# A change to a kernel

A Trainium2 kernel in raw Bass. Each change is traced through the code before it is run; then its result is given, and at the end why.

## The inputs

From the reference program:

~~~python
kernel_name = 'mk_gnn_preln_d2_gnn_r8_94fcc3'
~~~

The reference program's inputs, by name, type and shape:

~~~text
x: float32 [12500, 32]
src: int32 [200000]
dst: int32 [200000]
edge_attr_3: float32 [200000, 3]
edge_weight: float32 [200000]
L0_gnn_lift_W: float32 [8, 64, 32]
L0_gnn_lift_b: float32 [8, 32]
L0_gnn_proj_W: float32 [4, 64, 32]
L0_gnn_proj_b: float32 [4, 32]
L1_gnn_w1: float32 [1, 64]
L1_gnn_b1: float32 [64]
L1_gnn_w2: float32 [64, 384]
L1_gnn_b2: float32 [384]
~~~

## The kernel

This version passes the check below. Parts that the changes do not touch are left out, as marked.

~~~python
def build_gnn(nc, x, src, dst, edge_attr, edge_weight, lift_W, lift_b, proj_W, proj_b, w1, b1, w2, b2, out):
    from contextlib import ExitStack
    from math import pi, sqrt
    import concourse.bass as bass
    import concourse.mybir as mybir
    F32, I32, BF16, FP8 = mybir.dt.float32, mybir.dt.int32, mybir.dt.bfloat16, mybir.dt.float8e4
    ALU = mybir.AluOpType
    ACT = mybir.ActivationFunctionType
    AX = mybir.AxisListType.X
    N, D = x.shape
    E = src.shape[0]
    LANES = 128
# ... lines 13 to 25 left out
    CHUNKS, COLS_OF = 5, 5
    LANE_GROUPS = LANES // D
    UNIT_TILES = COLS_OF * LANE_GROUPS
    assert CHUNKS * UNIT_TILES == BLOCKS
    UNITS = CHUNKS * STEPS
# ... lines 31 to 36 left out
    SPILL_TURN, SPILL_BATCH, SPILL_RING = 72, 8, 2
# ... lines 38 to 52 left out
    QUAD = 4
# ... lines 54 to 56 left out
    ID_COLS = ID_CHUNKS * LANES
    QUAD_COLS = QUAD * BLOCKS
    PIECES = 10
    PIECE = SLOT_TILES // PIECES
    assert PIECE * PIECES == SLOT_TILES
    SRC_CHUNKS = -(-SLOT_TILES // LANES)
    assert SRC_CHUNKS == 16
    UNIT_COLS = UNIT_TILES * LANES
    RING = 5
    assert STEPS % RING == 0 and UNITS % 2 == 0
    PICK_BANKS = ((0, 3), (3, 5))
    PICK_COLS = COLS_OF * CAP
    HALF_TILES = UNIT_TILES // 2
    MARKED_BY_ACT = 8
    SPILL_PACE = 8
    SUMS_PER_BANK = 5
    SUM_BANKS = UNIT_TILES // SUMS_PER_BANK
    PARTS = 3
    BANK = 512
    PAIRS = BLOCKS_PADDED // 2
    GROUPS = PAIRS // 4
    ACC = BLOCKS_PADDED * D
    OUTS = -(-ACC // BANK)
    LIFTS, PROJS = lift_W.shape[0], proj_W.shape[0]
    LAYERS = LIFTS + PROJS
    assert RING + SPILL_PACE * (SPILL_BATCHES - 1) < UNITS
    HIDDEN, RADIAL = w2.shape
    assert 2 * HIDDEN == LANES
    U = 8
    PATHS = 3
    MIX_S, MIX_V = 4 * U * U, PATHS * U * U
    QUADS = UNIT_TILES // QUAD
    PAIR_QUADS = 2 * QUADS
    GROUP = 2 * QUAD
    GROUP_PAIRS = GROUP // 2
# ... lines 92 to 97 stand in the diff
    SPILL_PART = 24
    SPILL_PARTS = SPILL_TURN // SPILL_PART
    SPILL_QUADS = SPILL_PART // QUAD
    SPILL_GROUPS = SPILL_PART // GROUP
    MAIN_QUADS = UNITS * QUADS
    MAIN_GROUPS = MAIN_QUADS // 2
    assert SPILL_GROUPS == 3
    assert SPILL_BATCHES % 3 == 0 and SPILL_QUADS <= PAIR_QUADS
    EPS = 1e-5
    TINY_SQUARED = 1e-24
    norm0 = sqrt(4 * pi) / sqrt(2 * U)
    norm1 = sqrt(4 * pi) * sqrt(3.0) / sqrt(4 * U)
    y0 = 0.5 / sqrt(pi)
    c1 = sqrt(3.0 / (4.0 * pi))
    delta = 1.0 / sqrt(3.0)
    cross = 1.0 / sqrt(6.0)
    quad = 0.5 * sqrt(15.0 / pi) * sqrt(0.1) / 3.0
    table = nc.dram_tensor("table", [ROWS, D], F32).ap()
    feature_table = nc.dram_tensor("feature_table", [ROWS, D], F32).ap()
    slots = nc.dram_tensor("slots", [SLOT_ROWS, REC], F32).ap()
    block_ids = nc.dram_tensor("block_ids", [ID_COLS, EDGE_LANES], BF16).ap()
    marks = nc.dram_tensor("marks", [UNITS, LANES, 2 * UNIT_COLS // 4], I32).ap()
    src_rows = nc.dram_tensor("src_rows", [SRC_CHUNKS * LANES, LANES], BF16).ap()
    distances = nc.dram_tensor("distances", [SRC_CHUNKS * LANES, LANES], F32).ap()
    spill_distances = nc.dram_tensor("spill_distances", [SPILL_PART, LANES], F32).ap()
    half_offsets_dram = nc.dram_tensor("half_offsets_dram", [LANES * HALF_COLS], I32).ap()
    slot_tiles = slots[0:LIST_ROW, :].rearrange("(p t) w -> p t w", p=SLOTS)
    spill_records = slots[SPILL_ROW:TRASH_ROW, :].rearrange("(p t) w -> p t w", p=LANES)
    ctx = ExitStack()
    with ctx:
        def sb(name, shape, dt=F32):
            return ctx.enter_context(nc.sbuf_tensor(name, shape, dt))
        def sem(name):
            return ctx.enter_context(nc.semaphore(name))
        class Chain:
# ... lines 133 to 153 left out
        before = sb("before", [LANES, LANES])
# ... lines 155 to 157 left out
        ones_bf = sb("ones_bf", [LANES, LANES], BF16)
# ... lines 159 to 168 left out
        w2_in = sb("w2_in", [HIDDEN + 1, RADIAL])
        w2_mix = sb("w2_mix", [LANES, MIX_S + MIX_V])
# ... lines 171 to 206 left out
        carve.at = attr_at
# ... lines 208 to 212 left out
        carve.at = attr_at + 3 * EDGE_COLS
# ... lines 214 to 225 left out
        earlier = carve(2, QUAD * EDGE_LANES // 2).bitcast(BF16)[0:EDGE_LANES]
# ... lines 227 to 251 left out
        parts_words = carve(BLOCKS_PADDED * PARTS * D // 2)
        parts = parts_words.bitcast(BF16).rearrange("p (b c d) -> p b c d", c=PARTS, d=D)
# ... lines 254 to 258 left out
        message_words = carve(2 * UNIT_TILES * PARTS * D)
        message_parts = message_words.rearrange("p (k t c d) -> p k t c d", k=2, c=PARTS, d=D)
        message_halves = message_words.bitcast(BF16).rearrange("p (k t c d h) -> p k t c d h", k=2, c=PARTS, d=D, h=2)
        carve.at = messages_at
        spill_words = carve(SPILL_RING * SPILL_BATCH * 2 * PARTS * D)
        spill_parts = spill_words.rearrange("p (r t c h d) -> p r t c h d", r=SPILL_RING, t=SPILL_BATCH, c=PARTS, h=2)
        spill_tops = spill_words.bitcast(BF16).rearrange("p (r t c h d k) -> p r t c h d k", r=SPILL_RING, t=SPILL_BATCH,
                                                         c=PARTS, h=2, k=2)
        carve.at = max(carve.at, messages_at + 2 * UNIT_TILES * PARTS * D)
# ... lines 268 to 291 left out
        hidden = conv_space(2, QUAD // 2 * LANES)
        bias_bf = conv_space((MIX_S + MIX_V) // 2).bitcast(BF16)
# ... lines 294 to 300 left out
        edge_words = conv_space(3 * GROUP * PARTS * D)
        edge_parts = edge_words.rearrange("p (t c d) -> p t c d", c=PARTS, d=D)
        edge_halves = edge_words.bitcast(BF16).rearrange("p (t c d k) -> p t c d k", c=PARTS, d=D, k=2)
        far_words = conv_words[:, messages_at - loads_at - FAR_WORDS:messages_at - loads_at]
        far_rows = far_words.rearrange("p (s c) -> p s c", s=2)
        MARK_RING = QUADS
        lane_marks = message_words[:, 0:MARK_RING * QUAD * LANES // 2].bitcast(BF16).rearrange(
            "p (t n) -> p t n", n=LANES)
        lane_gaps = message_words[:, MARK_RING * QUAD * LANES // 2:(MARK_RING + 2) * QUAD * LANES // 2].bitcast(
            BF16).rearrange("p (t n) -> p t n", n=LANES)
        bias_at = (MARK_RING + 2) * QUAD * LANES // 2
        bias_words = message_words[HIDDEN:HIDDEN + 1, bias_at:bias_at + 2 * (MIX_S + MIX_V)].rearrange(
            "p (c n) -> p c n", c=2)
        bias_parts = message_words[HIDDEN:HIDDEN + 1, bias_at + 2 * (MIX_S + MIX_V):
                                   bias_at + 2 * (MIX_S + MIX_V) + PARTS * (MIX_S + MIX_V) // 2].bitcast(BF16).rearrange(
            "p (c n) -> p c n", c=PARTS)
        hg_words = hg.rearrange("p b d -> p (b d)")
        rec = hg_words[:, 0:2 * UNIT_TILES * REC].rearrange("p (s t w) -> p s t w", s=2, w=REC)
        gathered_rows = hg_words[:, 1024:1024 + 2 * UNIT_TILES * D].rearrange("p (s t d) -> p s t d", s=2, d=D)
        rec_tiles = rec.rearrange("p s t w -> p (s t) w")
        row_tiles = gathered_rows.rearrange("p s t d -> p (s t) d")
        spill_dist = hgT[0:SPILL_PART, 0, 0:LANES]
        assert 2 * UNIT_TILES * REC <= 1024 and SPILL_PART * LANES <= 2 * FAR_WORDS and bias_at + 4 * (MIX_S + MIX_V) <= 3840
        psum = ctx.enter_context(nc.psum_tensor("psum", [LANES, 8 * BANK], F32))
        def banks(first, n):
            return psum[:, first * BANK:(first + n) * BANK].rearrange("p (k c) -> p k c", k=n)
        ids_psum = banks(0, 4)
        same, looked_up = banks(0, 2)[0:EDGE_LANES], banks(2, 2)[0:EDGE_LANES]
        block_numbers = psum[:, 5 * BANK:5 * BANK + BLOCKS]
        lane_number = psum[0:BLOCKS, 5 * BANK + BLOCKS:5 * BANK + BLOCKS + 1]
        pair_counts = psum[0:BLOCKS, 4 * BANK:4 * BANK + QUAD_COLS]
        list_ranks = psum[:, 7 * BANK:7 * BANK + TURN]
        list_counts = psum[:, 7 * BANK + TURN:7 * BANK + 2 * TURN]
        list_totals = psum[:, 0:QUAD_COLS]
        list_within, list_added = banks(1, 2), banks(3, 2)
        src_psum, dist_psum = psum[:, 0:SRC_CHUNKS * LANES], psum[:, 4 * BANK:4 * BANK + SRC_CHUNKS * LANES]
        unit_sums, pair_picked = banks(0, SUM_BANKS), banks(4, 2)
        slots_of_unit = psum[:, 6 * BANK:6 * BANK + UNIT_TILES * D].rearrange("p (t d) -> p t d", d=D)
# ... lines 339 to 345 stand in the diff
        attr_loaded = sem("attr_loaded")
        pads_ready = sem("pads_ready")
        x_loaded = sem("x_loaded")
        params_loaded = sem("params_loaded")
        cleared = sem("cleared")
        constants_ready = sem("constants_ready")
        bf_ready = sem("bf_ready")
        empty_ready = sem("empty_ready")
        empties_stored = sem("empties_stored")
        lengths_squared = sem("lengths_squared")
        lengths_ready = sem("lengths_ready")
        blocks_ready = sem("blocks_ready")
        ids_psum_ready = sem("ids_psum_ready")
        ids_turned_ready = sem("ids_turned_ready")
        ids_stored = sem("ids_stored")
        ids_loaded = [sem(f"ids_loaded{s}") for s in range(2)]
        dst_turned_ready = sem("dst_turned_ready")
        columns_marked = sem("columns_marked")
        same_ready = sem("same_ready")
        earlier_ready = sem("earlier_ready")
        counts_ready = sem("counts_ready")
        counts_copied = sem("counts_copied")
        counts_added = sem("counts_added")
        looked_ready = sem("looked_ready")
        spilled_ready = sem("spilled_ready")
        spilled_counted = sem("spilled_counted")
        rows_staged = sem("rows_staged")
        recs_staged = sem("recs_staged")
        scatter_claimed = [sem(f"scatter_claimed{s}") for s in range(2)]
        scattered = [sem(f"scattered{s}") for s in range(2)]
        list_numbered = sem("list_numbered")
        list_claimed = [sem(f"list_claimed{s}") for s in range(2)]
        list_loaded = [sem(f"list_loaded{s}") for s in range(2)]
        list_marked = [sem(f"list_marked{s}") for s in range(2)]
        list_summed = sem("list_summed")
# ... lines 381 to 443 left out
        hidden_ready = sem("hidden_ready")
# ... lines 445 to 448 left out
        radial_used = sem("radial_used")
        messages_ready = sem("messages_ready")
        quad_added = sem("quad_added")
        sums_moved = sem("sums_moved")
        conv_load_claimed = sem("conv_load_claimed")
        conv_loaded = sem("conv_loaded")
        conv_claimed = sem("conv_claimed")
        spill_turned_ready = sem("spill_turned_ready")
# ... lines 457 to 464 left out
        def _(sp):
# ... lines 466 to 491 left out
            for lower in (0, HIDDEN):
                sp.dma_start(w1_col[lower:lower + HIDDEN, :], w1.rearrange("a q -> q a")).then_inc(params_loaded, 16)
                sp.dma_start(b1_col[lower:lower + HIDDEN, :], b1.rearrange("(q a) -> q a", a=1)).then_inc(params_loaded, 16)
            sp.dma_start(w2_in[0:HIDDEN, :], w2).then_inc(params_loaded, 16)
            sp.dma_start(w2_in[HIDDEN:HIDDEN + 1, :], b2.rearrange("(a q) -> a q", a=1)).then_inc(params_loaded, 16)
# ... lines 497 to 549 left out
            with sp.Fori(0, LAYERS, 1) as layer:
                def load_marks(j, q):
                    at = q if isinstance(j, int) else sp.snap(j * STEPS + q, min_val=0, max_val=UNITS - 1)
                    sp.wait_ge(unit_added, layer * UNITS + j * STEPS + q + 1)
                    for half, loaded in enumerate((picks_loaded, places_loaded)):
                        words = slice(half * UNIT_COLS // 4, (half + 1) * UNIT_COLS // 4)
# ... lines 556 to 565 left out
                with sp.Fori(1, CHUNKS, 1) as j:
# ... lines 567 to 575 left out
            for lower in (0, HIDDEN):
                sp.dma_start(bias_bf[lower:lower + PARTS, :], bias_parts).then_inc(weights_spread, 16)
            sp.dma_start(w2_mix[HIDDEN:2 * HIDDEN, :], w2_mix[0:HIDDEN, :]).then_inc(weights_spread, 16)
# ... lines 579 to 589 left out
        def _(pool):
# ... lines 591 to 682 left out
            with pool.Fori(0, turns, 1) as i:
                pool.wait_ge(spill_sums_added, i * SPILL_GROUPS + 2)
# ... lines 685 to 696 left out
        def _(dve):
# ... lines 698 to 701 left out
            for t in (zeros, xs, weights2):
                v.memset(t[tuple(slice(None) for _ in t.shape)], 0.0).then_inc(cleared, 1)
            for at, value in ((slice(0, 1), 0.0), (slice(1, 2), -1.0), (slice(2, 3), 0.0), (slice(3, 4), -1.0),
                              (slice(4, BLOCK_AT), 0.0), (slice(BLOCK_AT, REC), -1.0)):
# ... lines 706 to 709 left out
            v.tensor_copy(ones_bf[:, :], ones[:, :]).then_inc(bf_ready, 1)
# ... lines 711 to 729 left out
            v.engine_nop().then_inc(radial_used, 2)
            v.engine_nop().then_inc(sums_moved, 1)
# ... lines 732 to 869 left out
            def mark_list(p):
                return marks_of(list_marks[:, p, :, :], list_rec[:, p, :, BLOCK_AT], slice(0, TURN), LANES)
# ... lines 872 to 908 left out
            with dve.Fori(0, turns, 1) as i:
# ... lines 910 to 912 left out
                for q in range(2):
                    at = slice(q * QUAD, (q + 1) * QUAD)
# ... lines 915 to 944 left out
            for k in range(PIECES):
                at = slice(k * PIECE, (k + 1) * PIECE)
# ... lines 947 to 993 left out
            def weigh_unit(n, at, q):
                buf = q % 2
                halves = [slice(k * HALF_TILES, (k + 1) * HALF_TILES) for k in range(2)]
                row, left, least = (message_parts[:, buf, :, c, :] for c in range(PARTS))
                tops = [message_halves[:, buf, :, c, :, 1] for c in range(PARTS)]
# ... lines 999 to 1013 left out
            def join_chunk(j):
                to = hg[:, bass.ds(j * UNIT_TILES, UNIT_TILES), D:2 * D].rearrange(
                    "p (k t) d -> p k t d", t=SUMS_PER_BANK)
                for k in range(SUM_BANKS):
                    joined = v.tensor_reduce(
                        to[:, k, :, :], unit_sums[:, k, 0:SUMS_PER_BANK * PARTS * D].rearrange(
                            "p (t c d) -> p t d c", c=PARTS, d=D), AX, ALU.add)
                joined.then_inc(chunk_joined, 1)
            def weigh_spilled(turn):
                for k in range(SPILL_BATCHES):
                    nth = turn * SPILL_BATCHES + k
                    ring = slice((k % SPILL_RING) * SPILL_BATCH, (k % SPILL_RING + 1) * SPILL_BATCH)
                    at = slice(k * SPILL_BATCH, (k + 1) * SPILL_BATCH)
# ... lines 1027 to 1035 left out
                    row, left, least = (spill_parts[:, k % SPILL_RING, :, c, :, :] for c in range(PARTS))
                    tops = [spill_tops[:, k % SPILL_RING, :, c, :, :, 1] for c in range(PARTS)]
# ... lines 1038 to 1045 left out
                    v.tensor_tensor(spill_marks[:, ring, :],
# ... lines 1047 to 1082 left out
            for lift, first, layers in ((True, 0, LIFTS), (False, LIFTS, PROJS)):
                with dve.Fori(first, first + layers, 1) as layer:
# ... lines 1085 to 1096 left out
                    with dve.Fori(0, CHUNKS - 1, 1) as j:
# ... lines 1098 to 1101 left out
                    for q in range(1, STEPS):
                        weigh(CHUNKS - 1, q)
                    join(CHUNKS - 1)
# ... lines 1105 to 1108 left out
                    dve.wait_ge(chunk_joined, layer * CHUNKS + CHUNKS + 1)
# ... lines 1110 to 1116 left out
            v.memset(rec[:, :, :, 1:2], -1.0).then_inc(rec_cleared, 1)
            v.memset(rec[:, :, :, 2:REC], 0.0).then_inc(rec_cleared, 1)
            v.memset(gathered_rows, 0.0).then_inc(rec_cleared, 1)
            dve.wait_ge(params_loaded, 16 * (6 + 6))
            scal = w2_mix[0:HIDDEN + 1, 0:MIX_S].rearrange("q (u j) -> q u j", j=2 * U)
            vect = w2_mix[0:HIDDEN + 1, MIX_S:MIX_S + MIX_V].rearrange("q (u g j) -> q u g j", g=PATHS, j=U)
            paths = w2_in[:, 0:3 * U * U].rearrange("q (k u v) -> q k u v", k=3, v=U)
            path11 = w2_in[:, 3 * U * U:6 * U * U].rearrange("q (u v k) -> q u v k", v=U, k=3)
            for dst_ap, src_ap, factor in (
                    (scal[:, 0:U, 0:U], paths[:, 0], norm0 * y0),
                    (scal[:, 0:U, U:2 * U], paths[:, 1], norm0 * c1 * delta),
                    (scal[:, U:2 * U, 0:U], paths[:, 2], norm1 * c1 * delta),
                    (scal[:, U:2 * U, U:2 * U], path11[:, :, :, 2], norm1 * 3.0 * quad),
                    (vect[:, :, 1, :], path11[:, :, :, 0], norm1 * y0 * delta),
                    (vect[:, :, 2, :], path11[:, :, :, 1], norm1 * c1 * cross)):
                step(v.tensor_scalar(dst_ap, src_ap, factor, None, ALU.mult))
            step(v.scalar_tensor_tensor(vect[:, :, 1, :], path11[:, :, :, 2], -norm1 * quad, vect[:, :, 1, :],
                                        ALU.mult, ALU.add))
            step(v.tensor_tensor(scal[:, U:2 * U, U:2 * U], scal[:, U:2 * U, U:2 * U], vect[:, :, 1, :], ALU.add))
            v.tensor_tensor(vect[:, :, 0, :], vect[:, :, 1, :], vect[:, :, 2, :], ALU.add).then_inc(wide_ready, 1)
            bias = w2_mix[HIDDEN:HIDDEN + 1, :]
            tops = [t.bitcast(BF16).rearrange("p (n k) -> p n k", k=2)[:, :, 1] for t in
                    (bias, bias_words[:, 0, :], bias_words[:, 1, :])]
            dve.wait_ge(wide_ready, 2)
            v.tensor_copy(bias_parts[:, 0, :], tops[0]).then_inc(bias_split, 1)
            dve.wait_ge(bias_split, 1)
            v.tensor_tensor(bias_words[:, 0, :], bias, bias_parts[:, 0, :], ALU.subtract).then_inc(bias_split, 1)
            dve.wait_ge(bias_split, 2)
            v.tensor_copy(bias_parts[:, 1, :], tops[1]).then_inc(bias_split, 1)
            dve.wait_ge(bias_split, 3)
            v.tensor_tensor(bias_words[:, 1, :], bias_words[:, 0, :], bias_parts[:, 1, :], ALU.subtract
                            ).then_inc(bias_split, 1)
            dve.wait_ge(bias_split, 4)
            v.tensor_copy(bias_parts[:, 2, :], tops[2]).then_inc(bias_split, 1)
            conv_step, over_step = Chain(dve, "conv_steps"), Chain(dve, "over_steps")
# ... lines 1152 to 1160 stand in the diff
                vec = kind.row_of[:, g * GROUP:(g + 1) * GROUP, U:D].rearrange("p t (v k) -> p t v k", k=3)
                if kind is Main and g in (0, 2):
                    dve.wait_ge(rec_loaded[g // 2], 16 * i + 16)
                if kind is Over and g == 0:
                    dve.wait_ge(conv_loaded, 16 * i + 16)
                for q8 in (2 * g, 2 * g + 1):
                    dve.wait_ge(rows_gathered[q8], 16 * QUAD * i + 16 * QUAD * (kind.first_turn + 1))
                for f in range(3):
                    last = v.tensor_tensor(
                        framed[:, :, f * U:(f + 1) * U, :], vec,
                        frames_of(kind, g)[:, :, f:f + 1, :].to_broadcast([LANES, GROUP, U, 3]), ALU.mult)
                return kind.chain.mark(last)
            def inputs_of(g):
                return zs[:, BUFFER_OF[g] * GROUP:(BUFFER_OF[g] + 1) * GROUP, :, :]
            def project_sums(kind, g, framed_ready):
                kind.chain.after(framed_ready)
                return kind.chain.mark(v.tensor_reduce(
                    inputs_of(g)[:, :, 1:4, :].rearrange("p t f v -> p t (f v)"), framed[:, :, :, :], AX, ALU.add))
            def project_plus(kind, g, summed):
                z = inputs_of(g)
                kind.chain.after(summed)
                return kind.chain.mark(v.tensor_tensor(z[:, :, 4, :], z[:, :, 2, :], z[:, :, 3, :], ALU.add))
            def project_minus(kind, g, added):
                z = inputs_of(g)
# ... lines 1185 to 1191 stand in the diff
                                radial[:, bank, 0:MIX_S].rearrange("p t (u j) -> p t u j", j=2 * U),
                                z[:, :, 0:2, :].rearrange("p t (a f) v -> p t a (f v)", a=1).to_broadcast(
                                    [LANES, 2, 2 * U, 2 * U]), ALU.mult)
                v.tensor_tensor(prod_v[:, at, :, :].rearrange("p t (u g) j -> p t u (g j)", g=PATHS),
                                radial[:, bank, MIX_S:MIX_S + MIX_V].rearrange("p t (u j) -> p t u j", j=PATHS * U),
                                z[:, :, 2:5, :].rearrange("p t (a g) v -> p t a (g v)", a=1).to_broadcast(
                                    [LANES, 2, U, PATHS * U]), ALU.mult).then_inc(radial_used, 1)
            def group_step(kind, i, g, ahead):
                chain = kind.chain
                nth = i * kind.groups + g + kind.first_group
                nxt = (g + 1) % kind.groups
                parts_at = slice(BUFFER_OF[g] * GROUP, (BUFFER_OF[g] + 1) * GROUP)
                row, left, least = (edge_parts[:, parts_at, c, :] for c in range(PARTS))
                tops = [edge_halves[:, parts_at, c, :, 1] for c in range(PARTS)]
                dve.wait_ge(scalars_copied, nth + 1)
                multiply(kind, nth, g, 0)
                multiply(kind, nth, g, 1)
                if ahead:
                    framed_ready = project(kind, i + (g + 1) // kind.groups, nxt)
                multiply(kind, nth, g, 2)
                if ahead:
                    summed = project_sums(kind, nxt, framed_ready)
                multiply(kind, nth, g, 3)
                if ahead:
                    plus = project_plus(kind, nxt, summed)
                dve.wait_ge(radial_used, GROUP_PAIRS * nth + GROUP_PAIRS + 2)
                vectors = chain.mark(v.tensor_reduce(
                    sum_v[:, :, :, :].rearrange("p t u g -> p t (u g)"), prod_v[:, :, :, :], AX, ALU.add))
                if ahead:
                    minus = project_minus(kind, nxt, plus)
                if kind is Main:
                    dve.wait_ge(quad_added, nth + 1)
                scalars = chain.mark(v.tensor_reduce(row[:, :, 0:U], prod_s[:, :, 0:U, :], AX, ALU.add))
                v.tensor_reduce(coefs[:, :, :, 0], prod_s[:, :, U:2 * U, :], AX, ALU.add)
                chain.after(vectors)
# ... lines 1227 to 1248 left out
            def move_sums(j):
                dve.wait_ge(quad_added, j * (CHUNK_PAIRS * PAIR_GROUPS) + CHUNK_PAIRS * PAIR_GROUPS + 2)
                for k in range(2):
                    at = bass.ds(j * UNIT_TILES + k * SUM_BLOCKS, SUM_BLOCKS)
                    last = v.tensor_tensor(xs[:, at, :], xs[:, at, :],
                                           conv_sums[:, k, 0:SUM_BLOCKS * D].rearrange("p (b d) -> p b d", d=D), ALU.add)
                last.then_inc(sums_moved, 1)
            first_project(Main, 0)
            with dve.Fori(0, CHUNKS - 1, 1) as j:
                with dve.Fori(0, CHUNK_PAIRS, 1) as m:
                    i = j * CHUNK_PAIRS + m
                    token = conv_step.enter(i, PAIR_GROUPS * 10)
                    for g in range(PAIR_GROUPS):
                        group_step(Main, i, g, True)
                move_sums(j)
            conv_step.leave(token, (CHUNKS - 1) * CHUNK_PAIRS)
            with dve.Fori(0, CHUNK_PAIRS - 1, 1) as m:
                i = (CHUNKS - 1) * CHUNK_PAIRS + m
                token = conv_step.enter(m, PAIR_GROUPS * 10)
                for g in range(PAIR_GROUPS):
                    group_step(Main, i, g, True)
            conv_step.leave(token, CHUNK_PAIRS - 1)
            for g in range(PAIR_GROUPS):
                group_step(Main, UNIT_PAIRS - 1, g, g + 1 < PAIR_GROUPS)
            move_sums(CHUNKS - 1)
            half_regs = [dve.alloc_register(f"block_of_half{t}") for t in range(2 * GROUP)]
            xs_flat = xs[:, :, :].rearrange("p b d -> p (b d)")
            def add_halves(i, g):
                nth = i * SPILL_GROUPS + g
                dve.load(half_regs, half_offsets[0:1, bass.ds(i * (2 * SPILL_PART) + g * 2 * GROUP, 2 * GROUP)])
                dve.wait_ge(quad_added, nth + 1 + MAIN_GROUPS + 2)
                for t in range(2 * GROUP):
                    at = dve.snap(half_regs[t], min_val=0, max_val=(BLOCKS - 1) * D)
                    ins = v.tensor_tensor(xs_flat[:, bass.ds(at, D)], xs_flat[:, bass.ds(at, D)],
                                          half_sums[:, 2 * (g % 2) + t % 2, t // 2 * D:(t // 2 + 1) * D], ALU.add)
# ... lines 1284 to 1289 left out
            dve.wait_ge(sums_moved, CHUNKS + 1)
            with dve.Fori(0, turns, 1) as i:
                token = over_step.enter(i, 4 + (SPILL_GROUPS - 1) * 10 + 6 + SPILL_GROUPS * (2 * GROUP - 1))
                first_project(Over, i)
                for g in range(SPILL_GROUPS):
                    group_step(Over, i, g, g + 1 < SPILL_GROUPS)
                    if g:
                        dve.wait_ge(spill_sums_added, i * SPILL_GROUPS + g + 1)
                        add_halves(i, g - 1)
                dve.wait_ge(spill_sums_added, i * SPILL_GROUPS + SPILL_GROUPS + 1)
                add_halves(i, SPILL_GROUPS - 1)
                assert over_step.n == token[1], over_step.n
            dve.wait_ge(spill_sums_added, turns * SPILL_GROUPS + 2)
            v.memset(waited[:, 0:1], 0.0).then_inc(x_updated, 1)
        @block.scalar
        def _(act):
# ... lines 1306 to 1347 left out
            for lift, first, layers in ((True, 0, LIFTS), (False, LIFTS, PROJS)):
                with act.Fori(first, first + layers, 1) as layer:
                    act.wait_ge(h_ready, layer + 1)
                    a.activation(hg[:, :, 0:D], h, ACT.Copy).then_inc(h_copied, 1)
                    with act.Fori(0, CHUNKS, 1) as j:
                        for q in range(STEPS):
# ... lines 1354 to 1357 left out
                            for bank, (s0, s1) in enumerate(PICK_BANKS):
                                act.wait_ge(pair_gathered, 2 * n + bank + 1)
                                a.activation(to[:, s0:s1, :, :],
                                             pair_picked[:, bank, 0:(s1 - s0) * PICK_COLS].rearrange(
# ... lines 1362 to 1382 left out
            def load_far(i, half):
                for odd in range(2):
                    a.dma_start(far_rows[odd * HIDDEN:(odd + 1) * HIDDEN, half, :].rearrange("q (t n) -> q t n", n=LANES),
                                distances[bass.ds((2 * i + half) * UNIT_TILES, UNIT_TILES), :].rearrange(
                                    "(a t k) n -> k a t n", a=1, k=2)[odd].to_broadcast([HIDDEN, UNIT_TILES // 2, LANES])
                                ).then_inc(far_loaded[half], 16)
            def small_layer(nth, slot, far, first):
                if not first:
                    act.wait_ge(radial_ready, 2 * nth - 2)
                a.activation(hidden[:, slot, :], far, ACT.Relu, bias=b1_col[:, 0:1], scale=w1_col[:, 0:1]
                             ).then_inc(hidden_ready, 1)
            def main_small(i, q8):
                half, q = divmod(q8, QUADS)
# ... lines 1396 to 1412 left out
            def main_marks(i, q8):
                half, q = divmod(q8, QUADS)
# ... lines 1415 to 1417 left out
                mark_lanes(nth, q8, rec[:, half, q * QUAD:(q + 1) * QUAD, :],
                           isinstance(nth, int) and nth < MARK_RING, i * PAIR_GROUPS)
            def main_scalars(i, g):
                nth = i * PAIR_GROUPS + g
                for q8 in (2 * g, 2 * g + 1):
                    act.wait_ge(rows_gathered[q8], 16 * QUAD * i + 16 * QUAD)
                if not (isinstance(nth, int) and nth == 0):
                    act.wait_ge(radial_used, GROUP_PAIRS * nth - GROUP_PAIRS + 2)
                a.activation(zs[:, BUFFER_OF[g] * GROUP:(BUFFER_OF[g] + 1) * GROUP, 0, :],
                             row_tiles[:, g * GROUP:(g + 1) * GROUP, 0:U], ACT.Copy).then_inc(scalars_copied, 1)
            def pair_step(i, last):
                for q8 in range(PAIR_QUADS):
# ... lines 1430 to 1434 left out
                    if q8 % 2 == 0 and ahead > 2:
                        main_scalars(i + (q8 // 2 + 1) // PAIR_GROUPS, (q8 // 2 + 1) % PAIR_GROUPS)
                    if q8 % QUADS == QUADS - 1 and not last:
                        act.wait_ge(hidden_ready, i * PAIR_QUADS + q8 + 3)
# ... lines 1439 to 1450 left out
            act.wait_ge(sums_moved, CHUNKS + 1)
            with act.Fori(0, turns, 1) as i:
# ... lines 1453 to 1457 left out
                for odd in range(2):
                    a.dma_start(far_words[odd * HIDDEN:(odd + 1) * HIDDEN, 0:SPILL_PART // 2 * LANES].rearrange(
                        "q (t n) -> q t n", n=LANES),
                        spill_distances.rearrange("(a t k) n -> k a t n", a=1, k=2)[odd].to_broadcast(
                            [HIDDEN, SPILL_PART // 2, LANES])).then_inc(spill_far_loaded, 16)
# ... lines 1463 to 1465 left out
                def over_marks(q8):
                    mark_lanes(i * SPILL_QUADS + q8 + MAIN_QUADS, q8, spill_rec[:, q8 * QUAD:(q8 + 1) * QUAD, :], False,
                               i * SPILL_GROUPS + MAIN_GROUPS)
                def over_scalars(g):
                    nth = i * SPILL_GROUPS + g + MAIN_GROUPS
                    for q8 in (2 * g, 2 * g + 1):
                        act.wait_ge(rows_gathered[q8], 16 * QUAD * i + 16 * QUAD * (UNIT_PAIRS + 1))
                    act.wait_ge(radial_used, GROUP_PAIRS * nth - GROUP_PAIRS + 2)
# ... lines 1474 to 1488 left out
        def _(pe):
            mm = nc.tensor.matmul
            pe.wait_ge(bf_ready, 2)
            pe.wait_ge(cleared, 1)
            mm(pair_counts, zeros_bf[0:EDGE_LANES, 0:BLOCKS], zeros_bf[0:EDGE_LANES, 0:QUAD_COLS], start=True, stop=True)
# ... lines 1494 to 1501 left out
            def same_blocks(slot):
                for q in range(2):
                    for k in range(QUAD):
                        at = slice((q * QUAD + k) * EDGE_LANES, (q * QUAD + k + 1) * EDGE_LANES)
                        last = mm(same[:, q, k * EDGE_LANES:(k + 1) * EDGE_LANES], dst_turned[:, slot, at],
# ... lines 1507 to 1511 left out
            with pe.Fori(0, TURNS // 2, 1) as j:
                for s in range(2):
# ... lines 1514 to 1517 left out
                    for q in range(2):
                        for t in range(QUAD - 1):
                            last = mm(pair_counts[:, (t + 1) * BLOCKS:QUAD_COLS], dst_marks[:, s, q * QUAD + t, :],
# ... lines 1521 to 1524 left out
                        for t in range(QUAD):
                            k = q * QUAD + t
                            to = looked_up[:, q, t * BLOCKS:(t + 1) * BLOCKS]
                            mm(to, earlier[:, q, t * EDGE_LANES:(t + 1) * EDGE_LANES], src_marks[:, s, k, :],
                               start=True, stop=False)
                            last = mm(to, dst_turned[:, s, k * EDGE_LANES:(k + 1) * EDGE_LANES],
                                      counts_bf[:, q, t * BLOCKS:(t + 1) * BLOCKS], start=False, stop=True)
                        last.then_inc(looked_ready, 1)
                        for t in range(QUAD):
                            last = mm(pair_counts[:, 0:(t + 1) * BLOCKS], dst_marks[:, s, q * QUAD + t, :],
# ... lines 1535 to 1539 left out
                    mm(list_ranks, before_bf[0:EDGE_LANES, :], spilled_bf, start=True, stop=True)
                    mm(list_counts, ones_bf[0:EDGE_LANES, :], spilled_bf, start=True, stop=True
# ... lines 1542 to 1546 left out
            mm(list_totals, zeros_bf[:, 0:LANES], zeros_bf[:, 0:QUAD_COLS], start=True, stop=True)
            with pe.Fori(0, turns, 1) as i:
                pe.wait_ge(list_marked[0], i + 2)
                for q in range(2):
                    last = mm(list_totals, ones_bf[:, :], list_quad(0, q), start=False, stop=True, skip_group_check=True)
                last.then_inc(list_summed, 1)
            with pe.Fori(0, turns, 1) as i:
                pe.wait_ge(list_marked[1], i + 1)
                pe.wait_ge(list_placed, i + 1)
                for q in range(2):
                    mm(list_within[:, q, 0:QUAD_COLS], before_bf[:, :], list_quad(1, q), start=True, stop=True)
                    for t in range(1, QUAD):
                        mm(list_within[:, q, t * BLOCKS:QUAD_COLS], ones_bf[:, :], list_quad(1, q, 0, QUAD - t),
                           start=False, stop=True, skip_group_check=True)
                    for t in range(QUAD):
                        last = mm(list_added[:, q, 0:BLOCKS], ones_bf[:, :], list_quad(1, q, t, t + 1),
# ... lines 1563 to 1576 left out
            def gather(layer, n, q):
                cells = mark_ring[:, q % RING, 0, :].rearrange("p (c g l) -> p c g l", g=LANE_GROUPS, l=LANES)
                for bank, (s0, s1) in enumerate(PICK_BANKS):
                    for s in range(s0, s1):
                        for c in range(PARTS):
                            for g in range(LANE_GROUPS):
                                last = mm(pair_picked[D * g:D * (g + 1), bank, (s - s0) * PICK_COLS:(s - s0 + 1) * PICK_COLS],
                                          parts[:, q * SRC_PER_TILE + s, c, :], cells[:, :, g, CAP * s:CAP * (s + 1)],
                                          start=c == 0, stop=c == PARTS - 1)
                    last.then_inc(pair_gathered, 1)
            def loads_of(layer, j, q):
                return (layer * CHUNKS + j) * (STEPS // RING) + q // RING + 1
# ... lines 1589 to 1598 left out
            def clear_unit_sums(joined):
                pe.wait_ge(chunk_joined, joined + 1)
                for k in range(SUM_BANKS):
                    mm(unit_sums[:, k, 0:SUMS_PER_BANK * PARTS * D], zeros_bf[:, 0:LANES],
                       zeros_bf[:, 0:SUMS_PER_BANK * PARTS * D], start=True, stop=True)
            def add_unit(layer, j, n, q):
# ... lines 1605 to 1607 left out
                for t in range(UNIT_TILES):
                    to = (t % SUMS_PER_BANK) * PARTS * D
                    last = mm(unit_sums[:, t // SUMS_PER_BANK, to:to + PARTS * D],
# ... lines 1611 to 1614 left out
            def add_chunk(layer, j, more):
                first = (layer * CHUNKS + j) * STEPS
                for q in range(STEPS):
# ... lines 1618 to 1624 left out
                    if q == 1:
                        clear_unit_sums(layer * CHUNKS + j)
# ... lines 1627 to 1629 left out
            with pe.Fori(0, LAYERS, 1) as layer:
                pe.wait_ge(parts_ready, layer + 1)
                await_picks(layer, 0, 0)
                mm(slots_of_unit[:, 0, :], zeros_bf[:, 0:LANES], zeros_bf[:, 0:D], start=True, stop=True)
                gather(layer, layer * UNITS, 0)
                for j in range(CHUNKS):
                    add_chunk(layer, j, j + 1 < CHUNKS)
                turns = pe.value_load(spill_turns[0:1, 0:1], min_val=1, max_val=MAX_SPILL_TURNS)
                base = pe.value_load(spill_bases[0:1, bass.ds(layer, 1)], min_val=0, max_val=LAYERS * MAX_SPILL_TURNS)
                pe.wait_ge(chunk_joined, layer * CHUNKS + CHUNKS + 1)
                for k in range(7):
                    mm(psum[:, k * BANK:(k + 1) * BANK], zeros_bf[:, 0:LANES], zeros_bf[:, 0:BANK], start=True, stop=True)
                with pe.Fori(0, turns, 1) as i:
                    for k in range(SPILL_BATCHES):
                        nth = (base + i) * SPILL_BATCHES + k
                        pe.load(half_regs, half_offsets[0:1, bass.ds(
                            i * (2 * SPILL_TURN) + k * 2 * SPILL_BATCH, 2 * SPILL_BATCH)])
                        pe.wait_ge(spill_ready, 2 * nth + 2)
                        for t in range(2 * SPILL_BATCH):
                            to = pe.snap(half_regs[t], min_val=0, max_val=(BLOCKS - 1) * D)
                            ring = k % SPILL_RING
                            for c in range(PARTS):
                                last = mm(acc[:, bass.ds(to, D)], spill_marks[:, ring * SPILL_BATCH + t // 2, :],
                                          spill_tops[:, ring, t // 2, c, t % 2, :, 1],
                                          start=False, stop=True, skip_group_check=True)
                        last.then_inc(spill_used, 1)
                pe.wait_ge(hg_ready, layer + 1)
                pe.wait_ge(h_copied, layer + 1)
                def transposes(k):
                    for c in range(4):
                        b = 8 * k + 2 * c
                        last = nc.tensor.transpose(turned[:, k % 2, c * LANES:(c + 1) * LANES],
                                                   hg[:, b:b + 2, :].rearrange("p b d -> p (b d)"), identity[:, :])
                    last.then_inc(turned_ready, 1)
                transposes(0)
                for k in range(GROUPS):
                    if k + 1 < GROUPS:
                        if k >= 1:
                            pe.wait_ge(turned_copied, layer * GROUPS + k)
                        transposes(k + 1)
                    pe.wait_ge(turned_copied, layer * GROUPS + k + 1)
                    j = k // 2
                    if k % 2 == 0 and j >= 4:
                        pe.wait_ge(biased, layer * OUTS + j - 3)
                    for c in range(4):
                        to = (k % 2) * (BANK // 2) + c * 2 * D
                        last = mm(outs[:, j % 4, to:to + 2 * D], hgT[:, k % 2, c * LANES:(c + 1) * LANES],
                                  weights2[:, bass.ds(layer, 1), :].rearrange("p a c -> p (a c)"), start=True, stop=True)
                    if k % 2 == 1 or k == GROUPS - 1:
# ... lines 1679 to 1701 stand in the diff
                for t in range(GROUP):
                    tile = (g * GROUP + t) % UNIT_TILES
                    ring = ((2 * g + t // QUAD) % MARK_RING) * QUAD + t % QUAD
                    to = (tile % SUM_BLOCKS) * D
                    for c in range(PARTS):
                        last = mm(conv_sums[:, tile // SUM_BLOCKS, to:to + D], lane_marks[:, ring, :],
                                  edge_halves[:, BUFFER_OF[g] * GROUP + t, c, :, 1], start=False, stop=True,
                                  skip_group_check=True)
                last.then_inc(quad_added, 1)
            def clear_conv_sums(j):
                pe.wait_ge(sums_moved, j + 1)
# ... lines 1713 to 1738 stand in the diff
                pe.wait_ge(spill_sums_added, nth - MAIN_GROUPS + (2 if g == 0 else 1))
                pe.wait_ge(messages_ready, nth + 1)
                for t in range(GROUP):
                    ring = ((2 * g + t // QUAD) % MARK_RING) * QUAD + t % QUAD
                    for half in range(2):
                        own = slice(half * HALF, (half + 1) * HALF)
                        for c in range(PARTS):
                            last = mm(half_sums[:, 2 * (g % 2) + half, t * D:(t + 1) * D], lane_marks[own, ring, :],
                                      edge_halves[own, BUFFER_OF[g] * GROUP + t, c, :, 1], start=c == 0,
                                      stop=c == PARTS - 1)
                last.then_inc(quad_added, 1)
            turns = pe.value_load(conv_turns[0:1, 0:1], min_val=1, max_val=MAX_SPILL_TURNS * SPILL_PARTS)
            with pe.Fori(0, turns, 1) as i:
# ... lines 1752 to 1763 stand in the diff
def kernel(**inputs):
    import numpy as _np
    import concourse.bacc as _bacc
    from concourse import mybir as _mybir
    from concourse.bass_utils import run_bass_kernel_spmd as _run
    nc = _bacc.Bacc("TRN2", target_bir_lowering=False, num_devices=1)
    arrays, args = {}, []
    for name in _INS:
        a = _np.ascontiguousarray(inputs[name])
        arrays[f"in_{name}"] = a
        args.append(nc.dram_tensor(f"in_{name}", a.shape, _mybir.dt.from_np(a.dtype), kind="ExternalInput").ap())
    shape = arrays["in_x"].shape
    args.append(nc.dram_tensor("out_x", shape, _mybir.dt.float32, kind="ExternalOutput").ap())
    build_gnn(nc, *args)
    r = _run(nc, [arrays], core_ids=[0])
    return r.results[0]["out_x"]
~~~

## The check

Each version is built for the chip and then run in the instruction-level simulator with its race detector on. The run must end, and the outputs must be finite and agree with the reference within bounds. A version can fail by a data race, a semaphore race, a deadlock, NaN or inf, wrong values, a read of memory that it has not written, or a refusal by the build. The simulator fills memory that was never written with NaN and refuses most reads of bytes that still belong to an earlier tile.

## Change 1, to the kernel above

~~~diff
--- before.py
+++ after.py
@@ -92,6 +92,8 @@
     PAIR_GROUPS = 2 * UNIT_TILES // GROUP
     assert PAIR_GROUPS * GROUP == 2 * UNIT_TILES and PAIR_GROUPS == 5
     BUFFER_OF = (0, 1, 0, 1, 2)
+    TURN_PAIRS = PAIR_GROUPS * GROUP_PAIRS
+    RADIAL_PAIRS = 3
     CHUNK_PAIRS = STEPS // 2
     UNIT_PAIRS = UNITS // 2
     SUM_BLOCKS = UNIT_TILES // 2
@@ -339,7 +341,7 @@
         acc = psum[:, 0:ACC]
         acc3 = acc.rearrange("p (b d) -> p b d", d=D)
         turned, outs = banks(4, 2), banks(0, 4)
-        radial, conv_sums, half_sums = banks(0, QUAD), banks(4, 2), banks(4, 4)
+        radial, conv_sums, half_sums = banks(0, 2 * RADIAL_PAIRS), banks(6, 2), banks(4, 4)
         spill_dist_psum = psum[0:SPILL_PART, 7 * BANK + 256:7 * BANK + 256 + LANES]
         assert PICK_COLS * 3 <= BANK and SUMS_PER_BANK * PARTS * D <= BANK and SUM_BLOCKS * D <= BANK
         edges_loaded = sem("edges_loaded")
@@ -1152,9 +1154,13 @@
             class Main:
                 chain, groups, first_group, first_turn = conv_step, PAIR_GROUPS, 0, 0
                 row_of, rec_of = row_tiles, rec_tiles
+                def ring_of(g, pair):
+                    return (g * GROUP_PAIRS + pair) % RADIAL_PAIRS
             class Over:
                 chain, groups, first_group, first_turn = over_step, SPILL_GROUPS, MAIN_GROUPS, UNIT_PAIRS
                 row_of, rec_of = spill_rows, spill_rec
+                def ring_of(g, pair):
+                    return pair % 2
             def frames_of(kind, g):
                 return kind.rec_of[:, g * GROUP:(g + 1) * GROUP, FRAME:FRAME + 9].rearrange("p t (f k) -> p t f k", k=3)
             def project(kind, i, g):
@@ -1185,7 +1191,8 @@
                 kind.chain.after(added)
                 return kind.chain.mark(v.tensor_tensor(z[:, :, 3, :], z[:, :, 3, :], z[:, :, 2, :], ALU.subtract))
             def multiply(kind, nth, g, pair):
-                at, bank = slice(2 * pair, 2 * pair + 2), slice(2 * (pair % 2), 2 * (pair % 2) + 2)
+                at, ring = slice(2 * pair, 2 * pair + 2), kind.ring_of(g, pair)
+                bank = slice(2 * ring, 2 * ring + 2)
                 z = inputs_of(g)[:, at, :, :]
                 dve.wait_ge(radial_ready, GROUP_PAIRS * nth + pair + 1)
                 v.tensor_tensor(prod_s[:, at, :, :],
@@ -1679,23 +1686,23 @@
                         last.then_inc(products_ready, 1)
                 pe.wait_ge(biased, layer * OUTS + OUTS)
             pe.wait_ge(weights_spread, 16 * 3)
-            def radial_pair(nth, slot, pair):
-                pe.wait_ge(hidden_ready, nth + 1)
-                pe.wait_ge(radial_used, 2 * nth + pair + 1)
+            def radial_pair(group, pair, ring, held):
+                slot, upper = divmod(pair, 2)
+                pe.wait_ge(hidden_ready, 2 * group + slot + 1)
+                pe.wait_ge(radial_used, GROUP_PAIRS * group + pair + 3 - held)
                 for odd in range(2):
-                    mm(radial[:, 2 * pair + odd, 0:MIX_S + MIX_V], ones_bf[odd * HIDDEN:odd * HIDDEN + PARTS, :],
+                    mm(radial[:, 2 * ring + odd, 0:MIX_S + MIX_V], ones_bf[odd * HIDDEN:odd * HIDDEN + PARTS, :],
                        bias_bf[odd * HIDDEN:odd * HIDDEN + PARTS, :], start=True, stop=False)
                 for odd in range(2):
-                    last = mm(radial[:, 2 * pair + odd, 0:MIX_S + MIX_V],
-                              hidden[odd * HIDDEN:(odd + 1) * HIDDEN, slot, pair * LANES:(pair + 1) * LANES],
+                    last = mm(radial[:, 2 * ring + odd, 0:MIX_S + MIX_V],
+                              hidden[odd * HIDDEN:(odd + 1) * HIDDEN, slot, upper * LANES:(upper + 1) * LANES],
                               w2_mix[odd * HIDDEN:(odd + 1) * HIDDEN, :], start=False, stop=True)
                 last.then_inc(radial_ready, 1)
-            def first_quad(group):
-                for pair in range(2):
-                    radial_pair(2 * group, 0, pair)
-            def second_quad(group):
-                for pair in range(2):
-                    radial_pair(2 * group + 1, 1, pair)
+            def main_pair(group, g, pair):
+                at = (g * GROUP_PAIRS + pair) % TURN_PAIRS
+                radial_pair(group, pair, at % RADIAL_PAIRS, 2 if at < 2 else RADIAL_PAIRS)
+            def over_pair(group, pair):
+                radial_pair(group, pair, pair % 2, 2)
             def add_group(nth, g):
                 pe.wait_ge(lanes_marked, 2 * nth + 2)
                 pe.wait_ge(messages_ready, nth + 1)
@@ -1713,26 +1720,31 @@
                 for k in range(2):
                     mm(conv_sums[:, k, 0:SUM_BLOCKS * D], zeros_bf[:, 0:LANES], zeros_bf[:, 0:SUM_BLOCKS * D],
                        start=True, stop=True)
-            first_quad(0)
+            for pair in range(3):
+                main_pair(0, 0, pair)
             with pe.Fori(0, CHUNKS - 1, 1) as j:
                 clear_conv_sums(j)
                 with pe.Fori(0, CHUNK_PAIRS, 1) as m:
                     for g in range(PAIR_GROUPS):
                         nth = (j * CHUNK_PAIRS + m) * PAIR_GROUPS + g
-                        second_quad(nth)
-                        first_quad(nth + 1)
+                        main_pair(nth, g, 3)
+                        for pair in range(3):
+                            main_pair(nth + 1, g + 1, pair)
                         add_group(nth, g)
             clear_conv_sums(CHUNKS - 1)
             with pe.Fori((CHUNKS - 1) * CHUNK_PAIRS, UNIT_PAIRS - 1, 1) as m:
                 for g in range(PAIR_GROUPS):
-                    second_quad(m * PAIR_GROUPS + g)
-                    first_quad(m * PAIR_GROUPS + g + 1)
-                    add_group(m * PAIR_GROUPS + g, g)
+                    nth = m * PAIR_GROUPS + g
+                    main_pair(nth, g, 3)
+                    for pair in range(3):
+                        main_pair(nth + 1, g + 1, pair)
+                    add_group(nth, g)
             for g in range(PAIR_GROUPS):
                 nth = (UNIT_PAIRS - 1) * PAIR_GROUPS + g
-                second_quad(nth)
+                main_pair(nth, g, 3)
                 if g + 1 < PAIR_GROUPS:
-                    first_quad(nth + 1)
+                    for pair in range(3):
+                        main_pair(nth + 1, g + 1, pair)
                 add_group(nth, g)
             def add_over(nth, g):
                 pe.wait_ge(lanes_marked, 2 * nth + 2)
@@ -1752,12 +1764,16 @@
                 pe.wait_ge(conv_loaded, 16 * i + 16)
                 nc.tensor.transpose(spill_dist_psum, spill_rec[:, 0:SPILL_PART, 2], identity[:, :]
                                     ).then_inc(spill_turned_ready, 1)
-                first_quad(i * SPILL_GROUPS + MAIN_GROUPS)
+                pe.wait_ge(sums_moved, CHUNKS + 1)
+                for pair in range(2):
+                    over_pair(i * SPILL_GROUPS + MAIN_GROUPS, pair)
                 for g in range(SPILL_GROUPS):
                     nth = i * SPILL_GROUPS + g + MAIN_GROUPS
-                    second_quad(nth)
+                    for pair in range(2, GROUP_PAIRS):
+                        over_pair(nth, pair)
                     if g + 1 < SPILL_GROUPS:
-                        first_quad(nth + 1)
+                        for pair in range(2):
+                            over_pair(nth + 1, pair)
                     add_over(nth, g)
 _INS = ["x", "src", "dst", "edge_attr_3", "edge_weight", "L0_gnn_lift_W", "L0_gnn_lift_b", "L0_gnn_proj_W",
         "L0_gnn_proj_b", "L1_gnn_w1", "L1_gnn_b1", "L1_gnn_w2", "L1_gnn_b2"]
~~~

### Trace

1. The diff, hunk by hunk.
 - Hunk 1 adds `TURN_PAIRS` (5 × 4 = 20) and `RADIAL_PAIRS = 3`.
 - Hunk 2 moves PSUM views: `radial` goes from banks 0-3 to banks 0-5, and `conv_sums` from banks 4-5 to banks 6-7. `half_sums` (4-7) and `spill_dist_psum` (bank 7, columns 256:384, partitions 0:24) stay.
 - Hunk 3 adds `ring_of` to Main and Over.
 - Hunk 4 makes `multiply` read the bank pair of that ring.
 - Hunk 5 replaces the quad helpers on PE with `radial_pair`, `main_pair` and `over_pair`, touching `hidden_ready`, `radial_used` and `radial_ready`.
 - Hunk 6 reorders the PE main loops: pair 3 of the group, then pairs 0-2 of the next, then `add_group`.
 - Hunk 7 changes the PE spill loop and adds `pe.wait_ge(sums_moved, CHUNKS + 1)` after the transpose.

2. Sizes. D is 32 (U + 3U with U = 8), so `LANE_GROUPS` = 4, `UNIT_TILES` = 20, `QUADS` = 5, `PAIR_QUADS` = 10, `GROUP` = 8, `GROUP_PAIRS` = 4 and `SUM_BLOCKS` = 10. `MIX_S + MIX_V` = 256 + 192 = 448 columns, under the 512 of a bank. Six radial banks plus two for `conv_sums` are eight, so the two views are disjoint.

3. Do PE and DVE name the same ring? PE uses `at = (g * GROUP_PAIRS + pair) % TURN_PAIRS`, then `at % 3`; DVE uses `(4g + pair) % 3`. For the prefetch with g + 1 = 5, `at` is 0, 1, 2 and DVE sees g = 0 with pairs 0, 1, 2. Both give rings 0, 1, 2. For g = 2, pair 1: 9 % 3 = 0 on both sides. They agree. `ring_of` is called through the class, so no self argument is passed.

4. Is a ring released before it is rewritten? `radial_used` starts at 2 through `v.engine_nop().then_inc(radial_used, 2)` and gains one per pair. Let P = 4·group + pair. The wait P + 3 − held says that pair P − held has been multiplied.
 - Start: P = 0 waits for 1, P = 1 for 2, P = 2 for 2; all are met by the initial 2. P = 3 waits for 3, so pair 0 is done, and ring 0 is pair 0's.
 - Turn wrap: `at` = 18 has ring 0, 19 has ring 1 and 17 has ring 2. The next `at` = 0 follows ring 0 by two, `at` = 1 follows ring 1 by two, and held is 2 for both. `at` = 2 takes ring 2, last used five earlier, and held = 3 is stricter than needed.
 - `at` = 3 follows `at` = 0 by three. Correct everywhere.
 
 The increment sits on the second product only. DVE is in order, so this arrangement is as it was for the first product's read.

5. Can the deeper prefetch deadlock? `main_pair(nth+1, g+1, 2)` precedes `add_group(nth)`. It waits for `radial_used` of pair 4nth + 3, and for `hidden_ready` ≥ 2(nth+1) + 2.
 - DVE performs all four multiplies of group nth before `dve.wait_ge(quad_added, nth + 1)`. With the offset of two that `move_sums` shows, this asks for group nth − 2 only. No cycle.
 - ACT must make hidden quad 2nth + 3. `act.wait_ge(radial_ready, 2 * nth - 2)` with quad number 2nth + 3 asks for 4nth + 4, met by `main_pair(nth, g, 3)`, issued just before. That pair needs multiply 4nth only.
 - `main_scalars` for group nth + 1 waits for `radial_used` 4nth + 2, which is all of group nth − 1, already earlier.
 - The exact waits of `main_marks` are left out. A ring of five quads needs group nth − 2 or older for quad 2nth + 1, so the printed sizes point to no cycle.

6. Are the hidden slots right? `divmod(pair, 2)` gives slot 0 for pairs 0 and 1, slot 1 for pairs 2 and 3, with `upper` as column half. The wait 2·group + slot + 1 matches the quad number. A slot is rewritten only after both its pairs raised `radial_ready`. This closes.

7. Are banks 4-7 free when the main part starts? `turned` (4-5) is released by `pe.wait_ge(turned_copied, layer * GROUPS + k + 1)` for the last k; `outs` (0-3) by `pe.wait_ge(biased, layer * OUTS + OUTS)`. Bank 6 held `acc`, whose consumption precedes `hg_ready`, awaited by PE. Each radial bank opens with `start=True`, so its zero region is its own.

8. Later reuse of banks 4-5. `half_sums` for even g lies over radial ring 2, last multiplied in Main. `add_over` waits for `messages_ready` of a spill group, which comes after every Main multiply on DVE. Over radials use rings 0 and 1 (banks 0-3), and the last Main pairs 18 and 19 used rings 0 and 1, two earlier, as held = 2 says. Sound.

9. Bank 7 now. `conv_sums[:, 1, ...]` is bank 7, columns 0 to `SUM_BLOCKS * D` = 320. `spill_dist_psum` is bank 7, columns 256:384, partitions 0:24. They share columns 256:320 as bytes, and share the bank and quadrant in any case. Before the change `conv_sums` was in banks 4-5, with no contact.

10. What orders the first spill transpose after the last `move_sums`? PE's stream ends Main with `add_group(nth, 4)`, whose last matmul raises `quad_added`. Next come `value_load`, `pe.wait_ge(conv_loaded, 16 * i + 16)` and `nc.tensor.transpose(spill_dist_psum, ...)`. Only after that stands `pe.wait_ge(sums_moved, CHUNKS + 1)`. Meanwhile DVE, released by that same `quad_added`, runs `move_sums(CHUNKS - 1)`: k = 0 reads bank 6, k = 1 reads bank 7, columns 0:320. So the new wait does not protect this read.

11. Could `conv_loaded` carry the order instead? The printed gate in the Pool spill loop is `pool.wait_ge(spill_sums_added, i * SPILL_GROUPS + 2)`. For i = 0 it asks for 2. DVE's `add_halves` for turn 0 is preceded by `dve.wait_ge(spill_sums_added, i * SPILL_GROUPS + g + 1)` = 2 at g = 1, before any spill add has counted. So 2 is a starting value, not a result of the last move. For i ≥ 1 the gate does cover the earlier `half_sums` reads. Where the starting value is raised, and the rest of the Pool loop (lines 685 to 696), are left out. No printed line ties the first load to `sums_moved`; ACT and DVE each take their own `sums_moved` wait before the spill loop, which suggests that the load does not carry it.

12. Effect. The PE write and the DVE read of bank 7, partitions 0-31, are unordered. The Trainium skill's PSUM page says that two engines on one bank and quadrant at once raise a collision error, and here the bytes overlap too: distances could replace the sums of blocks 8 and 9 of the second half on 24 lanes. A race detector meets the missing order whatever the timing.

13. Weighing. The ring arithmetic, the counts and the prefetch close. The spill transpose into bank 7 ahead of the `sums_moved` wait is the one fault found, and it would be reported as a data race before wrong sums are compared. The remaining doubt is a gate in the left-out Pool or SP lines. Forecast: the version fails with a data race on PSUM bank 7 at the first spill turn.

Verdict before the run: it fails with a data race (chance of passing: 22 in 100).

### Result

The version failed with a data race.

~~~text
PsumBankConflict: PSUM bank conflict (core 0): PE WRITE(psum) and the earlier DVE READ(psum) both use PSUM bank 7, partitions 0-31, and nothing orders them: the earlier instruction is DVE instruction #18851 and engine PE is only synchronized with DVE instructions through #18849.
Prior Instruction I-6590 : DVE TensorTensor out=[dt.float32@xs_set+2880:[[3328, 128], [1, 320]]] in=[dt.float32@xs_set+2880:[[3328, 128], [1, 320]], dt.float32@psum_set+3584:[[4096, 128], [1, 320]]] op=AluOpType.add  update:S[sums_moved]++1
Current Instruction I-21695 :  PE Matmult wait:S[conv_loaded]>=R[PE_tmp_21692] out=[dt.float32@psum_set+3840:[[4096, 24], [1, 128]]] in=[dt.float32@identity_set:[[128, 128], [1, 128]], dt.float32@space_set+33874:[[42760, 128], [14, 24]]] start_tensor_calc=True stop_tensor_calc=True is_transpose=True tile_size=(128, 32) tile_position=(0, 0)  update:S[spill_turned_ready]++1
~~~

## Trying a fix

Step 10 found this. The prior DVE `TensorTensor` reads psum 3584 (7 × 512), 320 columns, in `move_sums`; the current PE transpose writes 3840, 128 columns, having waited only on `conv_loaded`. The `sums_moved` wait must precede it; PE is synchronized through #18849, short of #18851.

~~~diff
--- before.py
+++ after.py
@@ -1763,7 +1763,7 @@
             with pe.Fori(0, turns, 1) as i:
                 pe.wait_ge(conv_loaded, 16 * i + 16)
+                pe.wait_ge(sums_moved, CHUNKS + 1)
                 nc.tensor.transpose(spill_dist_psum, spill_rec[:, 0:SPILL_PART, 2], identity[:, :]
                                     ).then_inc(spill_turned_ready, 1)
-                pe.wait_ge(sums_moved, CHUNKS + 1)
                 for pair in range(2):
                     over_pair(i * SPILL_GROUPS + MAIN_GROUPS, pair)
~~~

`sums_moved` starts at 1 and gains one per chunk, so `CHUNKS + 1` includes the last move and orders both its bank reads before the transpose. That move needs only `quad_added` from the last `add_group`, which PE has already issued, so no cycle arises. No count or space changes, and later turns find the wait met. The small remaining risk is a fault hidden behind this one in the spill loop or in lines left out. Chance of passing: 91 in 100.

The patched version passed the check.

The run confirms that the wait ahead of the transpose orders the bank 7 read and that no other fault shows in the simulator; the patched version was not run on a chip. The patch cures the fault and keeps the whole change. It gives up only the overlap of the first spill transpose with the last `move_sums`, and in later turns the wait is already met.

## Why change 1 failed

The deciding rule comes from the check: accesses of two engines to one PSUM bank in the same 32-partition quadrant must be ordered. Here the bytes overlap as well: columns 256:320 on partitions 0 to 23. Before the change `conv_sums` lay in `banks(4, 2)`, away from the transpose's bank, so the transpose needed no wait for the last move.

A chip could be harmed too: the Trainium skill's PSUM page says that two engines on one bank and quadrant at the same time raise `PSUM_COLLISION`, and that a colliding reader mostly gets wrong data, and a transpose that came first would overwrite sums. Whether the two coincide on a chip was not run.

The trace in hindsight. The forecast was right. Steps 9 and 10 decided it, and both hold.

Step 11 rested on left-out lines. That the 2 of `spill_sums_added` is "a starting value" is an inference, and so is the cover for later turns, since the rest of the Pool loop is not printed. The result settles that `conv_loaded` does not order the first transpose behind the last move.

Step 5 leaves the waits of `main_marks` unseen; the patched version, with the same ring and prefetch, passed, so no deadlock came of them in the simulator.

To carry over. When a change moves a PSUM view to other banks, list every view of the new banks and check that each access by another engine to the same bank and quadrant is ordered, by a wait or a chain of waits, against the accesses to the moved view before and after it; a wait added one instruction too late orders nothing before it.
